# A change to a kernel

A Trainium2 kernel in Tile. Each change is traced through the code before it is run; then its result is given, and at the end why.

## The kernel

This version passes the check below. Parts that the changes do not touch are left out, as marked.

~~~python
import math
from contextlib import ExitStack
import numpy as np
import concourse.bass as bass
import concourse.tile as tile
from concourse import mybir
from concourse.masks import make_identity
from concourse._compat import with_exitstack
F32 = mybir.dt.float32
F16 = mybir.dt.float16
BF16 = mybir.dt.bfloat16
F8 = mybir.dt.float8e3
I32 = mybir.dt.int32
# ... lines 14 to 16 left out
PSUM = bass.MemoryType.PSUM
DRAM = bass.MemoryType.DRAM
P = 128
TW = 512
SHIFT = 9
LATER = float(TW)
# ... lines 23 to 25 left out
def general_path(ctx: ExitStack, tc: tile.TileContext, x, src, dst, ea, W_l1, b_l1, W_r1, W_l2, b_l2, W_r2,
               W0, b0, W1, b1, W2, b2, g0, be0, g1, be1, out):
    nc = tc.nc
    N, D = x.shape
    E, EC = ea.shape
    H1 = W_l1.shape[0]
    NB = -(-N // P)
    NPAD = NB * P
    NT = -(-N // TW)
    LASTB = N - (NB - 1) * P
    EXT = EC + 1
    NCH = E // P
    TAIL = E - NCH * P
    GC = 22
    NG = NCH // GC
    assert NG * GC == NCH and GC % 2 == 0 and 0 < TAIL <= P and NB % NGRP == 0
    SPARE = NT * NPAD * TW
    NEL = SPARE + 2 * P
    def tw(j):
        return min(TW, NPAD - j * TW)
    dram = ctx.enter_context(tc.tile_pool(name="dram", bufs=1, space=DRAM))
    adj = dram.tile([NEL, 1], F32, name="adj")
    adj_v = adj[0:SPARE, :].rearrange("(j i p w) o -> j p i (w o)", j=NT, p=P, w=TW)
    const = ctx.enter_context(tc.tile_pool(name="const", bufs=1))
# ... lines 50 to 52 left out
    cnt = const.tile([D, NPAD], F32, name="cnt")
# ... lines 54 to 67 left out
    with tc.tile_pool(name="wload", bufs=2) as wp, tc.tile_pool(name="wps", bufs=2, space=PSUM) as wps:
        def transposed(to, of):
            p = wps.tile([P, P], F32, name="wtr")
            k, m = of.shape
            nc.tensor.transpose(p[:m, :k], of, ident[:k, :k])
            nc.vector.tensor_copy(to, p[:m, :k])
        for to, w in ((wl1T, W_l1), (wr1T, W_r1), (wl2T, W_l2), (wr2T, W_r2)):
            t = wp.tile(list(w.shape), F32, name=f"w_{w.shape[0]}")
            nc.scalar.dma_start(t, w)
            transposed(to, t)
        for n, (w, b) in enumerate(((W0, b0), (W1, b1), (W2, b2))):
# ... lines 79 to 87 left out
        for n, (g, be) in enumerate(((g0, be0), (g1, be1))):
# ... lines 89 to 92 left out
    with tc.tile_pool(name="edge", bufs=1) as ep, tc.tile_pool(name="ework", bufs=3) as ew, \
            tc.tile_pool(name="eps1", bufs=1, space=PSUM) as ps1, \
            tc.tile_pool(name="eps2", bufs=3, space=PSUM) as ps2:
        NC1 = NCH + 1
        ids = {}
        with tc.tile_pool(name="prep", bufs=1) as pp:
            ints = {}
            for nm, a in (("dst", dst), ("src", src)):
                t = pp.tile([P, NC1], I32, name=nm + "_i")
# ... lines 102 to 105 left out
                ids[nm] = ep.tile([P, NC1], F32, name=nm + "_f")
                nc.vector.tensor_copy(ids[nm], t)
            for nm, v, op in (("lo", P - 1, ALU.bitwise_and), ("hi", 7, ALU.logical_shift_right)):
                t = pp.tile([P, NC1], I32, name="part", bufs=2)
                nc.vector.tensor_single_scalar(t, ints["dst"], v, op)
                ids[nm] = ep.tile([P, NC1], F32, name=nm + "_f")
                nc.vector.tensor_copy(ids[nm], t)
            where = ep.tile([P, NC1], I32, name="where")
            t = pp.tile([P, NC1], I32, name="part", bufs=2)
            row = pp.tile([P, NC1], F32, name="row")
            nc.vector.tensor_single_scalar(t, ints["dst"], SHIFT, ALU.logical_shift_right)
            nc.vector.tensor_copy(row, t)
            nc.vector.scalar_tensor_tensor(row, row, float(NPAD), ids["src"], ALU.mult, ALU.add)
            nc.vector.tensor_copy(t, row)
            nc.vector.tensor_single_scalar(where, t, SHIFT, ALU.logical_shift_left)
            t = pp.tile([P, NC1], I32, name="part", bufs=2)
            nc.vector.tensor_single_scalar(t, ints["dst"], TW - 1, ALU.bitwise_and)
            nc.vector.tensor_tensor(where, where, t, ALU.bitwise_or)
        ZW = NPAD
        with tc.tile_pool(name="zero", bufs=1) as zp:
            zero = zp.tile([P, ZW], F32, name="zero")
            nc.gpsimd.memset(zero, 0.0)
            tile_el = NPAD * TW
            for j in range(NT):
                eng = nc.sync if j % 2 == 0 else nc.scalar
                if tw(j) == TW:
                    flat = adj[j * tile_el : (j + 1) * tile_el, :].rearrange("(k p w) o -> k p (w o)", p=P, w=ZW)
                    for k in range(tile_el // (P * ZW)):
                        eng.dma_start(flat[k], zero)
                else:
                    w = tw(j)
                    eng.dma_start(adj_v[j, :, :, 0:w],
                                  zero[:, : NB * w].rearrange("p (i w) -> p i w", w=w))
            nc.sync.dma_start(adj[SPARE:, :].rearrange("(p k) o -> p (k o)", p=P), zero[:, 0:2])
        spare = ep.tile([P, GC], I32, name="spare")
        nc.gpsimd.iota(spare, pattern=[[0, GC // 2], [P, 2]], base=SPARE, channel_multiplier=1)
        order = ep.tile([P, 2, 2 * P], F32, name="order")
        nc.gpsimd.memset(order, 1.0)
        for k in range(2):
            nc.gpsimd.affine_select(out=order[:, k, :], in_=order[:, k, :], compare_op=ALU.is_ge, fill=LATER,
                                    base=-k * P, pattern=[[1, 2 * P]], channel_multiplier=-1)
        iota_lo = ep.tile([P, P], F32, name="iota_lo")
        nc.gpsimd.iota(iota_lo, pattern=[[1, P]], base=0, channel_multiplier=0,
# ... lines 149 to 155 left out
        after = mybir.DependencyInfo(mybir.DependencyClass.Sync, mybir.DependencyReason.DATA)
        def attributes(attr, c, n):
            lo = ew.tile([P, P], F32, name="lo")
            nc.vector.tensor_scalar(lo[:n], iota_lo[:n], ids["lo"][:n, c : c + 1], None, ALU.is_equal)
            rhs = ew.tile([P, NB, EXT], F32, name="rhs")
            hi = ids["hi"][:n, c : c + 1]
            nc.vector.tensor_scalar(rhs[:n, :, EC], iota_lo[:n, :NB], hi, None, ALU.is_equal)
            nc.vector.scalar_tensor_tensor(
                rhs[:n, :, :EC], iota_hi[:n, :NB].unsqueeze(2).to_broadcast([n, NB, EC]), hi,
                attr.unsqueeze(1).to_broadcast([n, NB, EC]), ALU.is_equal, ALU.mult)
            for s, (h0, h1) in enumerate(((0, HA), (HA, NB))):
# ... lines 167 to 169 left out
        def equal_edges(acc, col, c, k, n):
            rows = ps2.tile([P, 2, 2, P], F32, name="rows")
            for s, nm in enumerate(("dst", "src")):
                for i in range(k):
                    nc.tensor.transpose(rows[:n, s, i, :n], ids[nm][:n, c + i : c + i + 1].to_broadcast([n, n]),
                                        ident[:n, :n])
            r = rows[:n].rearrange("p s i e -> p s (i e)")
            for i in range(k):
                eq = ew.tile([P, 2 * P], F32, name="eq")
                eq2 = ew.tile([P, 2 * P], F32, name="eq2")
                w = k * n
                nc.vector.scalar_tensor_tensor(eq[:n, :w], r[:, 0, :w], ids["dst"][:n, c + i : c + i + 1],
                                               order[:n, i, :w], ALU.is_equal, ALU.mult)
                nc.vector.scalar_tensor_tensor(eq2[:n, :w], r[:, 1, :w], ids["src"][:n, c + i : c + i + 1],
                                               eq[:n, :w], ALU.is_equal, ALU.mult,
                                               accum_out=acc[:n, col + i : col + i + 1])
        def scatter(acc, c0, m, n):
            first = ew.tile([P, GC], I32, name="first")
            nc.vector.tensor_single_scalar(first[:n, :m], acc[:n, :m], LATER, ALU.is_lt)
            idx = ew.tile([P, GC], I32, name="idx")
            nc.vector.tensor_copy(idx[:n, :m], spare[:n, :m])
            nc.vector.copy_predicated(idx[:n, :m], first[:n, :m], where[:n, c0 : c0 + m])
            for i in range(m):
                st = nc.gpsimd.indirect_dma_start(
                    out=adj[:, :], out_offset=bass.IndirectOffsetOnAxis(ap=idx[:n, i : i + 1], axis=0),
                    in_=acc[:n, i : i + 1], in_offset=None, compute_op=ALU.add)
# ... lines 196 to 199 left out
                for other in pairs[-2] if len(pairs) > 1 else ():
                    tc.add_manual_dep(st.ins, other.ins.name, after, reason="the same elements of A")
                pairs[-1].append(st)
        for g in range(NG):
            c0 = g * GC
            attr = ew.tile([P, GC, EC], F32, name="attr")
            nc.sync.dma_start(attr, ea_main[:, c0 : c0 + GC, :])
            acc = ew.tile([P, GC], F32, name="acc")
# ... lines 208 to 212 left out
        attr = ew.tile([P, GC, EC], F32, name="attr")
        nc.sync.dma_start(attr[:TAIL, 0, :], ea[NCH * P :, :])
        acc = ew.tile([P, GC], F32, name="acc")
# ... lines 216 to 218 left out
        for s, (h0, h1) in enumerate(((0, HA), (HA, NB))):
# ... lines 220 to 225 left out
    def aggregate(nodes, j):
        w = tw(j)
        m = nodes.shape[2]
        agg = psa.tile([P, TW], F32, name="agg")
        for g in range(NB // NGRP):
            a = ap_.tile([P, NGRP, TW], F32, name="a")
            eng = nc.sync if g % 2 == 0 else nc.scalar
            eng.dma_start(a[:, :, :w], adj_v[j, :, g * NGRP : (g + 1) * NGRP, :w])
# ... lines 234 to 237 left out
    def layer_norm(y, v, nb):
# ... lines 239 to 241 left out
        nc.vector.tensor_reduce(s[:, :nb], v, AX.X, ALU.add)
        nc.vector.tensor_single_scalar(s[:, :nb], s[:, :nb], 1.0 / D, ALU.mult)
        nc.vector.tensor_sub(v, v, s[:, :nb].unsqueeze(2).to_broadcast([P, nb, D]))
        nc.scalar.activation(sq[:, :nb, :], v, AF.Square)
        nc.vector.tensor_reduce(q[:, :nb], sq[:, :nb, :], AX.X, ALU.add)
        nc.scalar.activation(q[:, :nb], q[:, :nb], AF.Sqrt, bias=eps_t, scale=1.0 / D)
        nc.vector.reciprocal(q[:, :nb], q[:, :nb])
        nc.vector.tensor_mul(y, v, q[:, :nb].unsqueeze(2).to_broadcast([P, nb, D]))
    def to_features(to, nodes, b0, nb):
        f = nodes.shape[2]
# ... lines 252 to 254 left out
        nc.scalar.copy(to[:, b0 * P : (b0 + nb) * P], t[:f, :nb, :].rearrange("f i p -> f (i p)"))
    with tc.tile_pool(name="sage", bufs=1) as sp:
        xc = sp.tile([P, NB, 2 * D], F32, name="xc")
        xT = sp.tile([D, NPAD], F32, name="xT")
        h1T = sp.tile([H1, NPAD], F32, name="h1T")
# ... lines 260 to 263 left out
        nc.sync.dma_start(xc[:LASTB, NB - 1, :D], x[(NB - 1) * P :, :])
# ... lines 265 to 274 left out
        for j in range(NT):
            w, s = tw(j), slice(j * TW, j * TW + tw(j))
            nb, bs = w // P, j * TW // P
            agg = aggregate(xc, j)
            nc.scalar.copy(cnt[:, s], agg[D:, :w])
# ... lines 280 to 301 left out
    with tc.tile_pool(name="mp", bufs=1) as mp:
        hT = mp.tile([D, NPAD], F32, name="hT")
        rT = mp.tile([D, NPAD], F32, name="rT")
        ext = mp.tile([EXT, NPAD], F32, name="ext")
# ... lines 306 to 310 left out
        for n in range(3):
            if n < 2:
                stats = work.tile([D, NT, nc.vector.BN_STATS_DIM], F32, name="stats")
            for j in range(NT):
                w, s = tw(j), slice(j * TW, j * TW + tw(j))
# ... lines 316 to 318 left out
                nc.vector.scalar_tensor_tensor(both[:D, :w], cnt[:, s], 1.0, hT[:, s], ALU.add, ALU.mult)
                nc.scalar.copy(both[D:, :w], agg[:D, :w])
# ... lines 321 to 338 left out
                else:
                    assert nb == 1
                    nc.sync.dma_start(out[bs * P :, :], y[:LASTB, 0, :])
# ... lines 342 to 344 left out
            nc.vector.bn_aggr(mv, stats.rearrange("p j s -> p (j s)"))
            sc = work.tile([D, 2], F32, name="sc")
            nc.scalar.activation(sc[:, 0:1], mv[:, 1:2], AF.Sqrt, bias=eps_t[:D])
            nc.vector.reciprocal(sc[:, 0:1], sc[:, 0:1])
            nc.vector.tensor_mul(sc[:, 0:1], sc[:, 0:1], gam[n])
            nc.vector.tensor_mul(sc[:, 1:2], mv[:, 0:1], sc[:, 0:1])
            nc.vector.tensor_sub(sc[:, 1:2], bet[n], sc[:, 1:2])
            for j in range(NT):
                w, s = tw(j), slice(j * TW, j * TW + tw(j))
                nb, bs = w // P, j * TW // P
                nc.scalar.activation(hT[:, s], rT[:, s], AF.Relu, bias=sc[:, 1:2], scale=sc[:, 0:1])
                t = psm.tile([P, 4, P], F32, name="tr")
                for i in range(nb):
# ... lines 358 to 365 stand in the diff
EAG = 32
HOT = 16
RUN = 2048
def expected(N, E, a, b):
    return E * (math.sqrt(min(b, N) / N) - math.sqrt(min(a, N) / N))
def slots_for(m):
    return math.ceil((m + 5 * math.sqrt(m) + 1) / P)
def window_plan(N, E):
    tiles = []
    for a in range(0, N, TW):
        n = min(TW, N - a)
        best, step = [0.0] + [1e18] * n, [None] * (n + 1)
        for i in range(n):
            for w in range(1, min(MAXW, n - i) + 1):
                k = slots_for(expected(N, E, a + i, a + i + w))
# ... lines 381 to 389 left out
def build_order(wins, dense=4):
    halves = []
    for j in range(dense):
        cost, half = 0, sum(k * (6 + w) for _, w, k in wins[j]) / 2
        for q, (_, w, k) in enumerate(wins[j]):
# ... lines 395 to 398 left out
    order = []
    for j in range(dense, len(wins)):
        order.append((j, wins[j], True))
        if halves:
            order.append(halves.pop(0))
    assert not halves
    return order
@with_exitstack
def gnn_kernel(ctx: ExitStack, tc: tile.TileContext, x, src, dst, ea, W_l1, b_l1, W_r1, W_l2, b_l2, W_r2,
               W0, b0, W1, b1, W2, b2, g0, be0, g1, be1, out):
    nc = tc.nc
    pin = tc.keep_in_program_order
    N, D = x.shape
    E, EC = ea.shape
    H1 = W_l1.shape[0]
    NB = -(-N // P)
    NPAD = NB * P
    NT = -(-N // TW)
    LASTB = N - (NB - 1) * P
    EP = max(p for p in range(1, P + 1) if E % (p * NSMP) == 0)
    EC1 = E // EP
    GAP = EC1 // NSMP
    def tw(j):
        return min(TW, NPAD - j * TW)
    wins = window_plan(N, E)
    order = build_order(wins)
    table, first_slot = [], []
    for _, ws, _ in order:
        first_slot.append(len(table))
        for d0, w, k in ws:
            table += [(d0, s * P) for s in range(k)]
    NS = len(table)
    R = -(-NS // P)
    subs = []
    for b in range(NB):
        n, c = slots_for(expected(N, E, b * P, (b + 1) * P)), 0
        while c < n:
            subs.append((b, c, min(EAG, n - c)))
            c += EAG
    assert len(subs) <= P
# ... lines 439 to 455 stand in the diff
        e_np[:, 0, i] = E - g * P
        e_np[:, 1, i] = np.arange(P) * g
        e_np[:, 2, i] = b * P
    c_dram = nc.inline_tensor(c_np, name="slot_table")
# ... lines 460 to 466 stand in the diff
        const = fast.enter_context(tc.tile_pool(name="fconst", bufs=1))
        ident = const.tile([P, P], F32, name="ident")
        make_identity(nc, ident)
        eps_t = const.tile([P, 1], F32, name="eps_t")
        nc.vector.memset(eps_t, EPS)
        res = const.tile([P, NB, D], F32, name="res")
        ext = const.tile([P, NPAD], F32, name="ext")
        cnt = const.tile([P, NB], F32, name="cnt")
        inv = const.tile([P, NB], F32, name="inv")
        parts = [const.tile([P, NB, 3 * D + 2], BF16, name="parts0"), const.tile([P, NB, 3 * D], BF16, name="parts1")]
        cks = const.tile([P, 4], F32, name="cks")
        apool = fast.enter_context(tc.tile_pool(name="fadj", bufs=3))
        work = fast.enter_context(tc.tile_pool(name="fwork", bufs=2))
# ... lines 480 to 489 left out
                maps.append(const.tile([D, 2 * D], F32, name=f"maps{n}"))
            extT.append(const.tile([P, D], F32, name=f"extT{n}"))
            nc.vector.memset(extT[n], 0.0)
        def load_weights():
            def transposed(to, of, at=0):
                p = psm.tile([P, P], F32, name="tr")
                k, m = of.shape
                nc.tensor.transpose(p[:m, :k], of, ident[:k, :k])
                nc.scalar.copy(to, p[:m, :k])
            nc.sync.dma_start(bl1, b_l1.rearrange("(p o) -> p o", o=1))
            nc.sync.dma_start(bl2, b_l2.rearrange("(o d) -> o d", o=1).to_broadcast([P, D]))
            for to, w in ((w1s[:D, :], W_l1), (w1s[D:, :], W_r1), (w2s[:, :D], W_l2), (w2s[:, D:], W_r2)):
# ... lines 502 to 507 stand in the diff
                    nc.sync.dma_start(t[:, 2 * D + r * EC: 2 * D + (r + 1) * EC], w[:, 2 * D:])
                nc.sync.dma_start(t[:, : 2 * D], w[:, : 2 * D])
                nc.sync.dma_start(extT[n][D: D + 1, :], b.rearrange("(o d) -> o d", o=1))
                if n == 0:
                    transposed(catT[0], t[:, : 2 * D])
                else:
                    transposed(maps[n - 1][:, D:], t[:, : D])
                    transposed(maps[n - 1][:, : D], t[:, D: 2 * D])
                transposed(extT[n][: 3 * EC, :], t[:, 2 * D:])
            for n, (g, be) in enumerate(((g0, be0), (g1, be1))):
                gam.append(const.tile([D, 1], F32, name=f"gam{n}"))
                bet.append(const.tile([D, 1], F32, name=f"bet{n}"))
                nc.sync.dma_start(gam[n], g.rearrange("(p o) -> p o", o=1))
                nc.sync.dma_start(bet[n], be.rearrange("(p o) -> p o", o=1))
        def one_hots(to, keys, iota):
            g, n = to.shape[1:]
            nc.vector.tensor_tensor(
                to.rearrange("p g (h two) -> p g h two", two=2),
                iota[:, :n].rearrange("p (h two) -> p h two", two=2).unsqueeze(1).to_broadcast([P, g, n // 2, 2]),
                keys.unsqueeze(2).to_broadcast([P, g, n // 2, 2]), ALU.is_equal)
        def split(to, v, nb):
            r = work.tile([P, 4, D], F32, name="sp_r")
            nc.scalar.copy(to[:, :, 0:D], v)
            nc.vector.tensor_sub(r[:, :nb, :], v, to[:, :, 0:D])
            nc.scalar.copy(to[:, :, D:2 * D], r[:, :nb, :])
            nc.vector.tensor_sub(r[:, :nb, :], r[:, :nb, :], to[:, :, D:2 * D])
            nc.vector.tensor_copy(to[:, :, 2 * D:3 * D], r[:, :nb, :])
        def view(a, j):
            w = tw(j)
            return a[:, : NB * w].rearrange("p (i w) -> p i w", w=w).bitcast(F8)
        def aggregate(psa, pt, tiles, n, src_first=False, feed=None, terms=None, sources=range(NB)):
            views = [view(a, j) for a, j in tiles]
            sums = [psa.tile([P, 4, TW // 2], F32, name="agg") for _ in tiles]
            blocks = [(k, i) for k, (_, j) in enumerate(tiles) for i in range(tw(j) // P)]
# ... lines 542 to 545 left out
            def term(k, i):
                if terms is not None:
                    at = tiles[k][1] * TW + i * P
                    nc.tensor.matmul(sums[k][:, i, : terms[1].shape[1]], terms[0][:, at: at + P], terms[1],
# ... lines 550 to 563 left out
        def add_parts(to, ps, nb):
            nc.vector.tensor_reduce(to, ps[:, :nb, : 3 * D].rearrange("p b (r d) -> p b d r", r=3), AX.X, ALU.add)
        def load_adj(j):
            a = apool.tile([P, NB * TW], mybir.dt.uint8, name="a")
            eng = nc.sync if j % 2 == 0 else nc.scalar
            eng.dma_start(a[:, : NB * tw(j)], adj8[j])
            return a
        def layer_norm(y, v, nb):
# ... lines 572 to 574 left out
            nc.vector.tensor_reduce(s[:, :nb], v, AX.X, ALU.add)
            nc.vector.tensor_single_scalar(s[:, :nb], s[:, :nb], 1.0 / D, ALU.mult)
            nc.vector.tensor_sub(v, v, s[:, :nb].unsqueeze(2).to_broadcast([P, nb, D]))
            nc.scalar.activation(sq[:, :nb, :], v, AF.Square)
            nc.vector.tensor_reduce(q[:, :nb], sq[:, :nb, :], AX.X, ALU.add)
            nc.scalar.activation(q[:, :nb], q[:, :nb], AF.Sqrt, bias=eps_t, scale=1.0 / D)
            nc.vector.reciprocal(q[:, :nb], q[:, :nb])
            nc.vector.tensor_mul(y, v, q[:, :nb].unsqueeze(2).to_broadcast([P, nb, D]))
        def transposed_tile(nd, nb):
# ... lines 584 to 587 left out
            nc.scalar.copy(mx[:, : nb * P], t[:, :nb, :].rearrange("f i p -> f (i p)"))
            return mx
        def first_layer(psa1, a, j):
            w, s = tw(j), slice(j * TW, j * TW + tw(j))
# ... lines 592 to 598 left out
            nc.scalar.copy(nd[:, :nb, D:], res[:, bs: bs + nb, :])
            add_parts(nd[:, :nb, :D], ps, nb)
            nc.vector.tensor_mul(nd[:, :nb, :D], nd[:, :nb, :D], ic.unsqueeze(2).to_broadcast([P, nb, D]))
# ... lines 602 to 610 left out
            nc.scalar.copy(z[:, :nb, :], pz[:, :nb, :D])
            nc.vector.tensor_add(res[:, bs: bs + nb, :], pz[:, :nb, D:], res[:, bs: bs + nb, :])
            split(parts[1][:, bs: bs + nb, :], z[:, :nb, :], nb)
        with ExitStack() as bld:
            ep = bld.enter_context(tc.tile_pool(name="edge", bufs=1))
            tab = ep.tile([P, 3, R + 1], F32, name="tab")
            etab = ep.tile([P, 3, NSUB], F32, name="etab")
            start_i = ep.tile([P, R + 1], I32, name="start_i")
            esub_i = ep.tile([P, NSUB], I32, name="esub_i")
            esub_f = ep.tile([P, 2, NSUB], F32, name="esub_f")
            rel = ep.tile([P, NSUB, EAG], F16, name="rel")
            iota = ep.tile([P, 512], F16, name="iota")
            nc.gpsimd.iota(iota, pattern=[[1, 512]], base=0, channel_multiplier=0,
                           allow_small_or_imprecise_dtypes=True)
            slots = bld.enter_context(ExitStack())
            pp = slots.enter_context(tc.tile_pool(name="prep", bufs=1))
            ew = slots.enter_context(tc.tile_pool(name="ework", bufs=2))
# ... lines 628 to 673 stand in the diff
            def near_samples(g):
                t0, t1 = SEARCH[g][0], min(SEARCH[g][1], R + 1)
# ... lines 676 to 682 stand in the diff
                        nc.tensor.matmul(c1[:, t: t + 1], less[g % 2][:, q, (t - t0) * P: (t - t0 + 1) * P], one[:EP, :],
# ... lines 684 to 698 stand in the diff
                pin(nc.vector.tensor_copy(start_i[:, s], near[:, s]))
            def first_attributes():
                stp = psm.tile([P, P], F32, name="lin")
                nc.tensor.transpose(stp, near[:, R: R + 1].to_broadcast([P, P]), ident)
                es = esub_f[:, 0, :]
                nc.vector.tensor_tensor(es, stp[:, :NSUB], etab[:, 0, :], ALU.min)
# ... lines 705 to 765 stand in the diff
                    made[c // HOT] = lo
                return made[c // HOT][:, c % HOT, :]
            built = {}
            def build(u):
                j, ws, last_step = order[u]
                if j not in built:
                    built[j] = apool.tile([P, NB * TW], mybir.dt.uint8, name="a")
                    if (j + 1) * TW > N:
                        nc.gpsimd.memset(built[j].bitcast(I32), 0)
                a = built[j]
                av = view(a, j)
                done = first_slot[u]
                todo, banks, at = [], [], 0
                for d0, w, k in ws:
                    if not banks or banks[-1][1] + w > MAXW:
                        banks.append([d0 - j * TW, 0])
                        at = 0
                    banks[-1][1] += w
                    todo += [(done + s, w * NB, len(banks) - 1, at, s == 0, s == k - 1) for s in range(k)]
                    done += k
                    at += w * NB
                runs = []
                for e, (slot, wc, *_) in enumerate(todo):
                    wp = wc + wc % 2
                    if not (runs and e and todo[e - 1][1] == wc and slot % P and (len(runs[-1]) + 1) * wp <= RUN):
                        runs.append([])
                    runs[-1].append(e)
                of_run = {e: (r[0], len(r), i) for r in runs for i, e in enumerate(r)}
                pair = rhs = None
                for e, (slot, wc, bank, col, first, last) in enumerate(todo):
# ... lines 796 to 804 stand in the diff
                    ends = e + 1 == len(todo) or todo[e + 1][2] != bank
                    if not ends or (bank % 2 == 0 and e + 1 < len(todo)):
                        continue
                    of = banks[bank // 2 * 2: bank + 1]
                    if len(of) == 2 and of[0][1] == of[1][1]:
                        (o, nd), _ = of
                        nc.scalar.activation(
                            av[:, :, o: o + 2 * nd].rearrange("p h (two d) -> p h two d", two=2),
                            pair[:, :, : nd * NB].rearrange("p two (d h) -> p h two d", h=NB), AF.Copy, saturate=False)
                    else:
                        for two, (o, nd) in enumerate(of):
                            nc.scalar.activation(av[:, :, o: o + nd],
                                                 pair[:, two, : nd * NB].rearrange("p (d h) -> p h d", h=NB),
                                                 AF.Copy, saturate=False)
                if not last_step:
# ... lines 820 to 826 stand in the diff
                    nc.gpsimd.memset(ids, 0)
                for i in range(max((t - first) * n, 0), min(max((t - first + 1) * n, 0), NSUB)):
                    g = subs[i][2]
                    nc.sync.dma_start(ids[:, i, :g], dst[bass.ds(start_of(i), P * g)].rearrange("(p c) -> p c", p=P))
            def start_of(i):
                return nc.values_load(esub_i[0:1, i: i + 1], engines=[mybir.EngineType.SP], min_val=0, max_val=E - subs[i][2] * P,
                                      skip_runtime_bounds_check_because="the position is a sum of counts and was clamped")
            def relative_dst():
                def each(v):
                    return v.unsqueeze(2).to_broadcast([P, NSUB, EAG])
                f = ids.bitcast(F32)
                nc.vector.tensor_tensor(pen, iota[:, :EAG].unsqueeze(1).to_broadcast([P, NSUB, EAG]),
                                        each(esub_f[:, 1, :]), ALU.is_lt)
                pin(nc.vector.tensor_tensor(f, ids, each(etab[:, 2, :]), ALU.subtract))
                nc.vector.scalar_tensor_tensor(rel, pen, -8192.0, f, ALU.mult, ALU.add)
            def attributes(todo):
                for i in todo:
# ... lines 844 to 847 left out
                    e32 = ew.tile([P, EAG, EC], F32, name="e32", bufs=3)
                    nc.sync.dma_start(e32[:, :g, :], ea[bass.ds(start_of(i), P * g), :].rearrange("(p c) f -> p c f", p=P))
                    d2 = ew.tile([P, EAG, 2], F16, name="e_d2")
                    nc.scalar.copy(d2[:, :g, :], rel[:, i, :g].unsqueeze(2).to_broadcast([P, g, 2]))
                    lhs, r = lhss[i % 2], e32[:, :g, :]
                    nc.scalar.copy(lhs[:, :g, 0:EC], r)
                    nc.vector.tensor_sub(r, r, lhs[:, :g, 0:EC])
                    nc.scalar.copy(lhs[:, :g, EC:2 * EC], r)
                    nc.vector.tensor_sub(r, r, lhs[:, :g, EC:2 * EC])
                    nc.scalar.copy(lhs[:, :g, 2 * EC:3 * EC], r)
                    for q in range(g):
                        if q % HOT == 0:
                            oh = hot.tile([P, HOT, P], BF16, name="lo")
                            n = min(HOT, g - q)
                            one_hots(oh[:, :n, :], d2[:, q: q + n, :], iota)
                        nc.tensor.matmul(ps[:, :P], lhs[:, q, :], oh[:, q % HOT, :], start=(c == 0 and q == 0),
# ... lines 864 to 867 left out
            for u, (j, _, _) in enumerate(order):
# ... lines 869 to 871 left out
                if u == len(order) - 1:
# ... lines 873 to 883 left out
            ew = bld.enter_context(tc.tile_pool(name="awork", bufs=2))
            hot = bld.enter_context(tc.tile_pool(name="ahot", bufs=2))
            lhss = [ew.tile([P, EAG, P], BF16, name=f"lhs{k}", bufs=1) for k in range(2)]
# ... lines 887 to 889 left out
            selfl = ew.tile([P, 1], F32, name="selfl", bufs=1)
# ... lines 891 to 893 left out
            per = -(-NSUB // NT)
            pair = aggregate(psa, parts[1], [(load_adj(j), j) for j in range(2)], 3 * D, True, lambda b: None,
                             sources=[b for j in ready for b in range(j * TW // P, (j * TW + tw(j)) // P)])
            for j in range(NT):
# ... lines 898 to 900 left out
                attributes(range(j * per, min((j + 1) * per, NSUB)))
                v = work.tile([P, 4, D], F32, name="z")
                add_parts(v[:, :nb, :], ps, nb)
                nc.vector.tensor_mul(v[:, :nb, :], v[:, :nb, :],
                                     inv[:, bs: bs + nb].unsqueeze(2).to_broadcast([P, nb, D]))
                nc.vector.tensor_add(v[:, :nb, :], v[:, :nb, :], res[:, bs: bs + nb, :])
                nc.vector.tensor_tensor(v[:, :nb, :], v[:, :nb, :], bl2.unsqueeze(1).to_broadcast([P, nb, D]), ALU.add)
                layer_norm(res[:, bs: bs + nb, :], v[:, :nb, :], nb)
                split(parts[0][:, bs: bs + nb, :], res[:, bs: bs + nb, :], nb)
            nc.vector.memset(cks, 0.0)
            nc.vector.tensor_reduce(cks[:, 0:1], cnt, AX.X, ALU.add)
            nc.vector.tensor_reduce(cks[D: D + 1, 1:2], ext[D: D + 1, :], AX.X, ALU.add)
# ... lines 913 to 917 left out
            nc.vector.tensor_single_scalar(bad[:, 0:1], tot[:, 0:1], float(E), ALU.is_equal)
            nc.vector.tensor_single_scalar(bad[:, 1:2], tot[:, 1:2], float(E + NPAD), ALU.is_equal)
            nc.vector.tensor_tensor(bad[:, 2:3], bad[:, 0:1], bad[:, 1:2], ALU.mult)
            ok_d = dram.tile([1, 1], I32, name="ok_d")
            ok_i = const.tile([P, 1], I32, name="ok_i")
# ... lines 923 to 925 left out
        hr = mp.tile([D, NPAD], F32, name="hr")
        own = mp.tile([P, NB, D], F32, name="own")
        ok_s = mp.tile([1, 1], I32, name="ok_s")
        psu = fast.enter_context(tc.tile_pool(name="fpsu", bufs=2, space=PSUM))
        nc.sync.dma_start(ok_s, ok_d)
        nc.vector.tensor_single_scalar(inv, cnt, 1.0, ALU.add)
        def next_input(n, b, sc, pt):
            nb, s = min(4, NB - b), slice(b * P, min(b + 4, NB) * P)
# ... lines 934 to 940 left out
            nc.vector.tensor_mul(o, u[:, :nb, D:], inv[:, b: b + nb].unsqueeze(2).to_broadcast([P, nb, D]))
# ... lines 942 to 945 left out
        def first_message(j, ps, stats):
            w, s = tw(j), slice(j * TW, j * TW + tw(j))
            nb, bs = w // P, j * TW // P
            h = res[:, bs: bs + nb, :]
            nd = work.tile([P, 4, P], F32, name="nd")
            nc.gpsimd.tensor_tensor(nd[:, :nb, :D], h, inv[:, bs: bs + nb].unsqueeze(2).to_broadcast([P, nb, D]), ALU.mult)
# ... lines 952 to 959 left out
        def message_layer(n, j, ps, stats):
            w, s = tw(j), slice(j * TW, j * TW + tw(j))
# ... lines 962 to 972 left out
            nc.vector.scalar_tensor_tensor(v[:, :nb, :], v[:, :nb, :], 0.0, res[:, bs: bs + nb, :], ALU.max, ALU.add)
# ... lines 974 to 977 left out
            else:
                assert nb == 1
                nc.sync.dma_start(out[bs * P:, :], y[:LASTB, 0, :])
        sc = None
        for n in range(3):
# ... lines 983 to 998 left out
            for j, ps in enumerate(sums):
# ... lines 1000 to 1014 left out
    with tc.If(ok_r == 0):
        general_path(tc, x, src, dst, ea, W_l1, b_l1, W_r1, W_l2, b_l2, W_r2,
                     W0, b0, W1, b1, W2, b2, g0, be0, g1, be1, out)
_INS = ['x', 'src', 'dst', 'edge_attr_16', 'L0_gnn_W_l1', 'L0_gnn_b_l1', 'L0_gnn_W_r1', 'L0_gnn_W_l2', 'L0_gnn_b_l2',
        'L0_gnn_W_r2', 'L1_gnn_W0', 'L1_gnn_b0', 'L1_gnn_W1', 'L1_gnn_b1', 'L1_gnn_W2', 'L1_gnn_b2', 'L1_gnn_g0',
        'L1_gnn_be0', 'L1_gnn_g1', 'L1_gnn_be1']
_OUTS = [((6250, 64), 'float32')]
def kernel(**inputs):
# ... lines 1023 to 1029 left out
    for name in _INS:
        a = _np.ascontiguousarray(inputs[name])
        arrays[f"in_{name}_dram"] = a
        args.append(nc.dram_tensor(f"in_{name}_dram", a.shape, _mybir.dt.from_np(a.dtype), kind="ExternalInput").ap())
    for i, (shape, dtype) in enumerate(_OUTS):
        dt = _mybir.dt.from_np(_np.dtype(dtype))
        args.append(nc.dram_tensor(f"out_{i}_dram", shape, dt, kind="ExternalOutput").ap())
# ... lines 1037 to 1041 left out
~~~

## The check

Each version is built for the chip and then run in the instruction-level simulator with its race detector on. The run must end, and the outputs must be finite and agree with the reference within bounds. A version can fail by a data race, a semaphore race, a deadlock, NaN or inf, wrong values, a read of memory that it has not written, or a refusal by the build. The simulator fills memory that was never written with NaN and refuses most reads of bytes that still belong to an earlier tile. Tile gives a tile its slot at its first write; tiles of one tag take their slots in the order in which the code first writes them, while other ready work may be reordered; a deadlock over slots is found when the kernel is built.

## Change 1, to the kernel above

~~~diff
--- before.py
+++ after.py
@@ -358,8 +358,7 @@
                     nc.tensor.transpose(t[:, i, :D], hT[:, (bs + i) * P : (bs + i + 1) * P], ident[:D, :D])
                 nc.vector.tensor_copy(h[:, bs : bs + nb, :], t[:, :nb, :D])
             nodes = h
-TAG = 1 << 29
-SBITS = 13
+NONE = 8191
 NSMP = 4
 SEARCH = ((0, 1, -1, -1), (1, 5, -1, 0), (5, 11, 1, 2), (11, 16, 3, 4), (16, 99, 5, 6))
 MAXW = 10
@@ -439,17 +438,15 @@
     last_b = {b: i for i, (b, _, _) in enumerate(subs)}
     PADE = P * (max(max(k for _, _, k in ws) for ws in wins) + 1)
     PADE = max(PADE, P * EAG)
-    NCMB = -(-(E + PADE) // P) * P
-    def bits(d):
-        return np.array(d << SBITS | TAG, np.int32).view(np.float32)
+    PADE = -(-PADE // 64) * 64
     c_np = np.zeros((P, 3, R + 1), np.float32)
-    c_np[:, 0] = bits(8190)
+    c_np[:, 0] = 8190
     c_np[:, 2] = 8190 * NB
     for s, (d0, off) in enumerate(table):
-        c_np[s % P, :, s // P] = bits(d0), off, d0 * NB
+        c_np[s % P, :, s // P] = d0, off, d0 * NB
     for i, (b, c, _) in enumerate(subs):
-        c_np[i, :2, R] = bits(b * P), c * P
-    t_np = np.ascontiguousarray(c_np[:, 0].T).reshape(1, -1)
+        c_np[i, :2, R] = b * P, c * P
+    t_np = np.ascontiguousarray(c_np[:, 0].T).reshape(1, -1).astype(np.int16)
     NSUB = len(subs)
     e_np = np.zeros((P, 3, NSUB), np.float32)
     for i, (b, c, g) in enumerate(subs):
@@ -460,7 +457,7 @@
     e_dram = nc.inline_tensor(e_np, name="attr_table")
     t_dram = nc.inline_tensor(t_np, name="first_edges")
     dram = ctx.enter_context(tc.tile_pool(name="fdram", bufs=1, space=DRAM))
-    cmb_d = dram.tile([NCMB, 1], I32, name="cmb_d")
+    ends = [dram.tile([E + PADE, 1], I32, name=f"ends{i}") for i in range(2)]
     adj8 = [dram.tile([P, NB * tw(j)], mybir.dt.uint8, name=f"adj8_{j}") for j in range(NT)]
     ok_t = None
     with ExitStack() as fast:
@@ -502,6 +499,7 @@
                 t = spare(w.shape[1])[: w.shape[0], :]
                 nc.sync.dma_start(t, w)
                 transposed(to, t)
+            load_x()
             for n, (w, b) in enumerate(((W0, b0), (W1, b1), (W2, b2))):
                 t = spare(2 * D + 3 * EC)[:D, :]
                 for r in range(3):
@@ -628,46 +626,43 @@
             hot = slots.enter_context(tc.tile_pool(name="hot", bufs=3))
             psd = slots.enter_context(tc.tile_pool(name="psd", bufs=2, space=PSUM))
             psa1 = slots.enter_context(tc.tile_pool(name="fpsa1", bufs=1, space=PSUM))
-            scratch = apool.tile([P, NB * TW], mybir.dt.uint8, name="a")
             room = ext.bitcast(mybir.dt.uint8)
-            cmb = scratch[:EP, : 4 * EC1].bitcast(I32)
-            sr = scratch[:EP, 4 * EC1: 8 * EC1].bitcast(I32)
-            thr = scratch[:EP, 8 * EC1: 8 * EC1 + 4 * P * (R + 1)].bitcast(F32)
             most = max(min(b, R + 1) - a for a, b, *_ in SEARCH)
             size = 2 * NSMP * P * most
             less = [room[:EP, i * size: (i + 1) * size].bitcast(BF16).rearrange("p (q s) -> p q s", q=NSMP) for i in range(2)]
-            assert R < 23
+            assert R < 23 and max(2 * size, size + 4 * NSUB * EAG) <= 4 * NPAD - 2 * P * (R + 1) and 2 * NSUB * EAG <= size
             free = [parts[1].rearrange("p b c -> p (b c)").bitcast(F32)]
             def spare(n):
                 k = free[0].shape[1] - n
                 t, free[0] = free[0][:, k:], free[0][:, :k]
                 return t
-            pad = spare((NCMB - E) // 64).bitcast(I32)
-            nc.sync.dma_start(cmb, dst.rearrange("(p c) -> p c", p=EP))
-            nc.scalar.dma_start(sr, src.rearrange("(p c) -> p c", p=EP))
-            nc.gpsimd.memset(pad, 8191 << SBITS | TAG)
+            smp = pp.tile([EP, NSMP], I32, name="smp")
+            thr = room[:EP, 4 * NPAD - 2 * P * (R + 1):].bitcast(mybir.dt.int16)
+            early = SEARCH[1][1] * P
+            t_ap = t_dram.ap() if hasattr(t_dram, "ap") else t_dram
+            pad = spare(2 * PADE // 64).bitcast(I32).rearrange("p (i c) -> p i c", i=2)
+            nc.sync.dma_start(smp, dst.rearrange("(p q c) -> p q c", p=EP, q=NSMP)[:, :, 0])
+            nc.scalar.dma_start(thr[:, :early], t_ap[:, :early].to_broadcast([EP, early]))
+            for end, of, eng in ((ends[0], dst, nc.sync), (ends[1], src, nc.scalar)):
+                eng.dma_start(end[0: E, :].rearrange("(p c) o -> p (c o)", p=80), of.rearrange("(p c) -> p c", p=80))
+            nc.scalar.dma_start(tab, c_dram.ap() if hasattr(c_dram, "ap") else c_dram)
+            nc.gpsimd.memset(pad[:, 0, :], NONE)
+            nc.gpsimd.memset(pad[:, 1, :], 0)
             one = pp.tile([P, 1], BF16, name="one")
             nc.gpsimd.memset(one, 1.0)
-            early = SEARCH[1][1] * P
-            t_ap = t_dram.ap() if hasattr(t_dram, "ap") else t_dram
-            nc.scalar.dma_start(thr[:, :early], t_ap[:, :early].to_broadcast([EP, early]))
-            nc.scalar.dma_start(tab, c_dram.ap() if hasattr(c_dram, "ap") else c_dram)
-            nc.scalar.dma_start(cmb_d[E: NCMB, :].rearrange("(p c) o -> p (c o)", p=64), pad[:64, :])
-            nc.vector.memset(res[:, NB - 1, :], 0.0)
-            nc.sync.dma_start(res[:, : NB - 1, :], x[0: (NB - 1) * P, :].rearrange("(b p) d -> p b d", p=P))
-            nc.sync.dma_start(res[:LASTB, NB - 1, :], x[(NB - 1) * P:, :])
+            for end, i in zip(ends, range(2)):
+                nc.sync.dma_start(end[E:, :].rearrange("(p c) o -> p (c o)", p=64), pad[:64, i, :])
             nc.gpsimd.memset(parts[0][:, :, 3 * D: 3 * D + 1], 1.0)
-            smp = pp.tile([EP, NSMP], I32, name="smp")
-            every = slice(0, (NSMP - 1) * GAP + 1, GAP)
-            def combine(to, d_, s_):
-                nc.vector.tensor_scalar(to, d_, TAG >> SBITS, SBITS, ALU.bitwise_or, ALU.logical_shift_left)
-                pin(nc.vector.tensor_tensor(to, to, s_, ALU.bitwise_or))
-            combine(smp, cmb[:, every], sr[:, every])
-            combine(cmb, cmb, sr)
-            nc.scalar.dma_start(cmb_d[0: E, :].rearrange("(p c) o -> p (c o)", p=EP), cmb)
+            smf = pp.tile([EP, NSMP], F32, name="smf")
+            nc.vector.tensor_copy(smf, smp)
+            def load_x():
+                nc.vector.memset(res[:, NB - 1, :], 0.0)
+                pin(nc.vector.memset(res[:, :, 0:1], 0.0))
+                nc.sync.dma_start(res[:, : NB - 1, :], x[0: (NB - 1) * P, :].rearrange("(b p) d -> p b d", p=P))
+                nc.sync.dma_start(res[:LASTB, NB - 1, :], x[(NB - 1) * P:, :])
             blks = [spare(GAP).bitcast(I32) for _ in range(most)]
             junk = spare(GAP // 2).bitcast(BF16)
-            assert free[0].shape[1] >= (order[0][0] * TW + TW) // P * 3 * D // 2
+            assert free[0].shape[1] >= (order[0][0] * TW + TW) // P * 3 * D // 2 and first_slot[4] > SEARCH[-1][3] * P
             near = pp.tile([P, R + 1], F32, name="near")
             pos = pp.tile([P, R + 1], I32, name="pos")
             c2 = pp.tile([P, R + 1], F32, name="c2")
@@ -676,7 +671,7 @@
                 s, n = slice(t0, t1), (t1 - t0) * P
                 for q in range(NSMP):
                     pin(nc.vector.tensor_scalar(less[g % 2][:, q, :n], thr[:, t0 * P: t1 * P],
-                                                smp[:, q: q + 1].bitcast(F32), None, ALU.is_gt))
+                                                smf[:, q: q + 1], None, ALU.is_gt))
                 c1 = psm.tile([P, R + 1], F32, name="lin")
                 for t in range(t0, t1):
                     for q in range(NSMP):
@@ -684,15 +679,16 @@
                                          start=(q == 0), stop=(q == NSMP - 1))
                 pin(nc.vector.tensor_scalar(near[:, s], c1[:, s], -1.0, 0.0, ALU.add, ALU.max))
                 pin(nc.vector.tensor_single_scalar(pos[:, s], near[:, s], float(GAP), ALU.mult))
-                for t in range(t0, t1):
+            def gather_behind(g):
+                for t in range(SEARCH[g][0], min(SEARCH[g][1], R + 1)):
                     pin(nc.gpsimd.indirect_dma_start(
-                        out=blks[t % most], out_offset=None, in_=cmb_d[:, :],
+                        out=blks[t % most], out_offset=None, in_=dst.rearrange("(e o) -> e o", o=1),
                         in_offset=bass.IndirectOffsetOnAxis(ap=pos[:, t: t + 1], axis=0)))
             def first_edges(g):
                 t0, t1 = SEARCH[g][0], min(SEARCH[g][1], R + 1)
                 s = slice(t0, t1)
                 for t in range(t0, t1):
-                    pin(nc.vector.tensor_scalar(junk, blks[t % most].bitcast(F32), tab[:, 0, t: t + 1], None,
+                    pin(nc.vector.tensor_scalar(junk, blks[t % most], tab[:, 0, t: t + 1], None,
                                                 ALU.is_lt, ALU.add, accum_out=c2[:, t: t + 1]))
                 nc.vector.scalar_tensor_tensor(near[:, s], near[:, s], float(GAP), c2[:, s], ALU.mult, ALU.add)
                 nc.vector.tensor_add(near[:, s], near[:, s], tab[:, 1, s])
@@ -705,61 +701,64 @@
                 nc.vector.tensor_add(es, es, etab[:, 1, :])
                 nc.vector.tensor_copy(esub_i, es)
                 nc.vector.tensor_sub(esub_f[:, 1, :], stp[:, :NSUB], es)
-            def search(t):
-                if t < 0:
-                    near_samples(0)
-                    near_samples(1)
-                    split_x(0, 2)
-                    first_edges(0)
-                    split_x(2, 5)
-                    return
-                for g, (_, _, t0, t1) in enumerate(SEARCH):
-                    if t == t1:
-                        first_edges(g)
-                        if g == len(SEARCH) - 1:
-                            first_attributes()
-                for g, (_, _, t0, t1) in enumerate(SEARCH):
-                    if t == t0:
-                        near_samples(g)
             def split_x(c0, c1):
                 for b in range(c0 * 4, min(c1 * 4, NB), 4):
                     nb = min(4, NB - b)
                     split(parts[0][:, b: b + nb, :], res[:, b: b + nb, :], nb)
-            search(-1)
-            load_weights()
-            nc.scalar.dma_start(etab, e_dram.ap() if hasattr(e_dram, "ap") else e_dram)
-            nc.sync.dma_start(thr[:, early:], t_ap[:, early:].to_broadcast([EP, P * (R + 1) - early]))
-            cols = {}
+            cols, fetched = {}, {}
+            def fetch(t):
+                fetched[t] = rows = ew.tile([P, 2, P], I32, name="rows")
+                for end, i in zip(ends, range(2)):
+                    pin(nc.gpsimd.indirect_dma_start(
+                        out=rows[:, i, :], out_offset=None, in_=end[:, :],
+                        in_offset=bass.IndirectOffsetOnAxis(ap=start_i[:, t: t + 1], axis=0)))
             def columns(t):
-                if t in cols:
-                    return cols[t]
-                rows = ew.tile([P, P], I32, name="rows")
-                pin(nc.gpsimd.indirect_dma_start(
-                    out=rows, out_offset=None, in_=cmb_d[:, :],
-                    in_offset=bass.IndirectOffsetOnAxis(ap=start_i[:, t: t + 1], axis=0)))
-                search(t)
-                if t == 0:
-                    split_x(5, NB)
+                rows = fetched.pop(t)
                 hi = ew.tile([P, P], I32, name="hi")
                 key = ew.tile([P, 2, P], F32, name="key")
-                nc.vector.tensor_scalar(hi, rows, 7, 63, ALU.logical_shift_right, ALU.bitwise_and)
-                dl = ew.tile([P, P], I32, name="dl")
-                nc.vector.tensor_scalar(dl, rows, SBITS, (1 << SBITS) - 1, ALU.logical_shift_right, ALU.bitwise_and)
-                nc.vector.tensor_single_scalar(rows, rows, P - 1, ALU.bitwise_and)
-                nc.scalar.copy(key[:, 1, :], rows)
-                nc.vector.scalar_tensor_tensor(key[:, 0, :], dl, float(NB), hi, ALU.mult, ALU.add)
+                nc.vector.tensor_single_scalar(hi, rows[:, 1, :], 7, ALU.logical_shift_right)
+                nc.vector.scalar_tensor_tensor(key[:, 0, :], rows[:, 0, :], float(NB), hi, ALU.mult, ALU.add)
+                nc.vector.scalar_tensor_tensor(key[:, 1, :], hi, -float(P), rows[:, 1, :], ALU.mult, ALU.add)
                 nc.vector.tensor_scalar(key[:, 0, :], key[:, 0, :], tab[:, 2, t: t + 1], 2000.0, ALU.subtract, ALU.min)
                 kp = psm.tile([P, 2, P], F32, name="lin")
                 for i in range(2):
                     nc.tensor.transpose(kp[:, i, :], key[:, i, :], ident)
-                gather_dst(t)
                 k2 = ew.tile([P, 2, P, 2], F16, name="k2")
                 nc.scalar.copy(k2, kp.unsqueeze(3).to_broadcast([P, 2, P, 2]))
                 cols[t] = k2, {}
                 cols.pop(t - 2, None)
-                return cols[t]
+            def on_slot(slot):
+                t, c = divmod(slot, P)
+                if c == (32 if t == 0 else 0):
+                    for g, (*_, t1) in enumerate(SEARCH):
+                        if t == t1:
+                            first_edges(g)
+                            if g == len(SEARCH) - 1:
+                                first_attributes()
+                    if t + 1 < R:
+                        fetch(t + 1)
+                    for g, (_, _, t0, _) in enumerate(SEARCH):
+                        if t == t0:
+                            near_samples(g)
+                            gather_behind(g)
+                    gather_dst(t)
+                if c == (96 if t == 0 else 64) and t + 1 < R:
+                    columns(t + 1)
+                if t == 0 and 48 <= c and c % HOT == 0:
+                    n = -(-NB // 4)
+                    split_x((c - 48) // HOT * n // 5, (c - 32) // HOT * n // 5)
+            near_samples(0)
+            gather_behind(0)
+            near_samples(1)
+            first_edges(0)
+            fetch(0)
+            gather_behind(1)
+            columns(0)
+            load_weights()
+            nc.sync.dma_start(thr[:, early:], t_ap[:, early:].to_broadcast([EP, P * (R + 1) - early]))
+            nc.sync.dma_start(etab, e_dram.ap() if hasattr(e_dram, "ap") else e_dram)
             def lo_hot(t, c):
-                k2, made = columns(t)
+                k2, made = cols[t]
                 if c // HOT not in made:
                     lo = hot.tile([P, HOT, P], BF16, name="lo")
                     one_hots(lo, k2[:, 1, c // HOT * HOT: (c // HOT + 1) * HOT, :], iota)
@@ -796,9 +795,10 @@
                     t, c = divmod(slot, P)
                     wp = wc + wc % 2
                     e0, g, i = of_run[e]
+                    on_slot(slot)
                     if i == 0:
                         rhs = hot.tile([P, RUN], BF16, name="rhs")[:, : g * wp].rearrange("p (g n) -> p g n", n=wp)
-                        one_hots(rhs, columns(t)[0][:, 0, c: c + g, :], iota)
+                        one_hots(rhs, cols[t][0][:, 0, c: c + g, :], iota)
                     if bank % 2 == 0 and first and col == 0:
                         pair = psd.tile([P, 2, 512], F32, name="pair")
                     nc.tensor.matmul(pair[:, bank % 2, col: col + wc], lo_hot(t, c), rhs[:, i, :wc], start=first, stop=last)
@@ -820,7 +820,7 @@
                     return None
                 nc.sync.dma_start(adj8[j], a[:, : NB * tw(j)])
                 return a
-            ids = room[:, 2 * size: 2 * size + 4 * NSUB * EAG].bitcast(I32).rearrange("p (i g) -> p i g", g=EAG)
+            ids = room[:, size: size + 4 * NSUB * EAG].bitcast(I32).rearrange("p (i g) -> p i g", g=EAG)
             pen = room[:, : 2 * NSUB * EAG].bitcast(F16).rearrange("p (i g) -> p i g", g=EAG)
             def gather_dst(t, first=SEARCH[-1][3] + 1, n=36):
                 if t == first:
~~~

### Trace

1. The hunks in order.
- Constants: `TAG` and `SBITS` go, `NONE = 8191` comes.
- Tables: `c_np[:, 0]` holds plain dst numbers, and `t_np` becomes int16. `PADE` is rounded to 64.
- DRAM: `cmb_d` becomes `ends[0]` and `ends[1]`, each `[E + PADE, 1]`.
- `load_weights` calls `load_x()`.
- Setup: the scratch tile of tag `a` goes. `thr` moves to the tail of `room` (the bytes of `ext`), `pad` doubles, and `smp`, `smf` and two DRAM-to-DRAM copies are used.
- `near_samples` loses its gathers to `gather_behind`, which reads `dst`; `first_edges` compares int32 `blks`.
- `search` and the lazy `columns` become `fetch`, `columns` and `on_slot`.
- `lo_hot` and `build` read `cols[t]`.
- `ids` moves from `2 * size` to `size`.

2. Sizes. N = 6250, so NB = 49, NPAD = 6272 and NT = 13. The assertions `NG * GC == NCH` and `0 < TAIL` fit E = 200000 (1562 = 71·22, tail 64). Then EP = 125, EC1 = 1600, GAP = 400. E / 80 = 2500, so the two copies' `p=80` divides. With E = 200000, the E term drops out of the tail: `end[E:, :]` has PADE elements, a multiple of 64.

3. PADE. Node 0 expects about 2530 edges, giving `slots_for` = 22. Joining node 1 raises a cost of the form k·(6+w) from 224 to 248, so k stays near 22 if that is the planner's cost (its lines are left out). PADE = max(23·128, 4096) = 4096. The largest read behind E is 21·128 + 128 = 2816 for a slot, which fits.

4. Does the free list still meet its assertion? `parts[1]` has 49·192/2 = 4704 fp32 columns. `pad` takes 2·4096/64 = 128, `blks` takes 6·400 = 2400 and `junk` takes 200. That leaves 1976. The requirement is (4·512 + 512)/128·192/2 = 1920. It holds by 56. A `most` of 7 would give 1576, but the earlier version with a 64-column pad would then also have failed at 1640, so `most` is 6.

5. The `room` assertion. size = 2·4·128·6 = 6144. NSUB: blocks 0, 1, 2 give 8, 4, 3; blocks 3 to 13 give two each; 35 blocks give one. The sum is 72, which agrees with `n=36` used twice. size + 4·72·32 = 15360. The bound is 25088 − 256·(R+1), at least 19200 for R = 22. 2·72·32 = 4608 is below 6144. All three parts hold.

6. `first_slot[4] > 768`. Order is tile 4, half of 0, tile 5, half of 0, tile 6. Tile 4 has about 13500 edges and some 140 or more slots, tile 5 about 130 or more, and tile 0 at least 57243/128 = 447 before slack. Tile 0's windows carry about one slack slot in three, so about 660. The total is near 1,000. The planner is partly unseen, so this closes as an estimate.

7. Are sample comparisons the same? Before, thr `d<<13` exceeded a combined key exactly when d was larger. Now `thr > smf` counts samples with dst < d, the same set. `smp` reads index p·1600 + q·400, the old `every` positions. Its DRAM side has a stride of 400 elements; the Trainium skill's DMA page calls a strided last dim one descriptor per element. At most 500 such descriptors arise. int16 holds 8190, and the VectorE converts to fp32 exactly below 2^24.

8. `gather_behind`: `pos` is at most 499·400, so 400 elements end at 200000, inside `dst`. `first_edges` counts ints below `tab[:, 0]`, now plain dst. The resulting start is near·400 + count + offset, as before.

9. Who writes `ends` before `fetch(0)`? The two copies and the two pad DMAs write all of [0, E) and [E, E+PADE) under tracked DRAM tiles, traced before `fetch(0)`. The queues alone would not order HBM writes against the gather, but the Tile dependency on the tile brings a semaphore wait. `pad` is filled on both `i` before its DMA. This closes.

10. Keys. `hi` = src>>7 is 0 to 48; key 0 = dst·49 + hi; key 1 = src − 128·hi, which equals src & 127. A pad edge has dst 8191: 8191·49 minus at most 6249·49 exceeds 2000, so it clamps to 2000, outside every window of at most 490 columns. All values are exact in fp32 and 2000 is exact in fp16.

11. Loops of `on_slot`. Prelude: `near_samples(0)`, gather 0, `near_samples(1)`, `first_edges(0)`, `fetch(0)`, gather 1, `columns(0)`. Slot 32: `first_edges(1)` gives starts 1 to 4, then `fetch(1)`. Slot 96: `columns(1)`. Slot 128: `cols[1]` exists; `fetch(2)`, `near_samples(2)`, gather into `blks` 5, 0 to 4, whose readers were traced at slot 32. t = 2: `first_edges(2)` gives 5 to 10, before `fetch(5)` at t = 4. t = 4 gives 11 to 15, before `fetch(11)`. t = 6 gives 16 onward and the attribute starts. Last trip: t = R−1 skips both by `t + 1 < R`. Slots are visited consecutively, so no trigger is missed.

12. Slot lifetime. `rows` and `k2` have bufs=2. `columns(t+1)` reuses the `k2` of t−1, whose one-hots were all traced before slot 128·t. A run never crosses `slot % P == 0`, so `cols[t]` serves a whole run. No circular wait appears.

13. Does `ids` overwrite live samples? `less[1]` lies at [size, 2·size), last used by g = 3 at t = 3. `gather_dst` first acts at t = 7 (for t = 6 its range is empty). Its memset and the reads are views of `ext`, so they are ordered. `thr` lies above 15360 and is untouched.

14. Late `thr[:, early:]` load: g = 0 and 1 read only columns below 5·128 = 640, loaded earlier. g = 2 reads at t = 1, after the full load is traced. `etab` is first needed at t = 6.

15. `load_x`: the extra memset of column 0 precedes both DMAs, which overwrite it except rows 106 to 127 of the last block, which stay zero. `split_x` with n = 13 runs (0,2), (2,5), (5,7), (7,10), (10,13) at c = 48 to 112. This finishes inside unit 0, which needs at least 106 slots before slack and about 170 with it. All blocks are split before `parts[0]` is used after unit 0. The closure finds `load_x` because `load_weights()` is called after its definition.

16. Names: `ends` inside `build` is a local of `build`; `fetch` reads the outer list. Whether unseen lines call `search` or use `cmb` cannot be told from the print. SBUF: `rows` adds 512 B per buffer and `dl` removes the same.

17. Forecast: no printed line gives a fault. The riskiest new access is the `fetch` gather out of `ends` past E, closed by the pad DMAs over all PADE elements. The residual risk lies in the tight 1976 against 1920 and in the unseen planner.

Verdict before the run: it passes the check (chance of passing: 82 in 100).

### Result

The version passed the check.

## Why change 1 passed

A near version read memory that it had not written, or went out of bounds:

~~~text
RuntimeError: Attempt to read data for sbuf tensor res_82 (id: 8) accessed memory that's partially uninitialized
~~~

From that version to this one:

~~~diff
--- before.py
+++ after.py
@@ -657,4 +657,5 @@
             nc.vector.tensor_copy(smf, smp)
             def load_x():
+                nc.vector.memset(res[:, NB - 1, :], 0.0)
                 pin(nc.vector.memset(res[:, :, 0:1], 0.0))
                 nc.sync.dma_start(res[:, : NB - 1, :], x[0: (NB - 1) * P, :].rearrange("(b p) d -> p b d", p=P))
~~~

The easiest place to break is the last block of `res`. With N = 6250, `NB` is 49 and `LASTB` is 6250 − 48·128 = 106. The second DMA of `load_x` fills only `res[:LASTB, NB - 1, :]`, so rows 106 to 127 of block 48 get nothing from `x`. `split_x` then passes `res[:, b: b + nb, :]` to `split`, which reads all 128 partitions and all D = 64 columns.

`pin(nc.vector.memset(res[:, :, 0:1], 0.0))` covers one column. The other 63 columns of those 22 rows, 1386 elements, are written only by `nc.vector.memset(res[:, NB - 1, :], 0.0)`. The near version differs by that one line and stopped with "sbuf tensor res_82 ... partially uninitialized". The message names the tensor but no reading instruction; the `split` of the last block is likely the one. The rule, that the reads in `split` may not take never-written bytes, comes from the check and the message; the bounds come from the code.

The kernel before the change had the same memset directly before its two loads. Here it moved into `load_x`, which `load_weights()` calls before `build` reaches the `split_x` steps, so the rows are zero by then. What unwritten rows would do on a chip was not run.

The trace in hindsight. The forecast was right. Step 15 decided it: it follows rows 106 to 127 through both DMAs and says they "stay zero", and it places `split_x` later. It names only the column-0 memset and never says that the whole-block memset supplies the other 63 columns, and step 17 ranks a different access as the riskiest. Two details of the trace are false, and neither changes a conclusion. In step 4 the earlier pad had (NCMB - E) // 64 = 4160 // 64 = 65 columns, not 64, because `NCMB` rounds 204096 up to 204160, so the earlier remainder for a `most` of 7 would be 1639, not 1640, still under 1920. In step 11 only `blks` 1 to 4 were read at slot 32: block 0 was read by `first_edges(0)` in the prelude, and block 5 had no earlier reader.

E = 200000 is inferred from the assertions, not printed. The slot totals in step 6 and the value of `most` in step 4 rest partly on left-out planner lines. The pass settles that those assertions hold, and that no unseen line needs `search` or `cmb`.

To carry over. When a load and its padding memset are moved or a memset is added beside them, check for the partly filled last block that the memsets cover every column of the rows past `LASTB` that a full-partition read takes.
